# A change to a kernel

A Trainium2 kernel in raw Bass. Each change is traced through the code before it is run; then its result is given, and at the end why.

## The inputs

From the reference program:

~~~python
kernel_name = 'mk_pixart_resid_d1_seqx_r4_7ef65d'
~~~

The reference program's inputs, by name, type and shape:

~~~text
x: float32 [16, 128, 256]
ctx_1024: float32 [16, 128, 256]
cond_1024: float32 [16, 256]
L0_xcond_ln1_w: float32 [256]
L0_xcond_ln1_b: float32 [256]
L0_xcond_ln2_w: float32 [256]
L0_xcond_ln2_b: float32 [256]
L0_xcond_Wq: float32 [1024, 256]
L0_xcond_Wkv: float32 [2048, 256]
L0_xcond_Wo: float32 [256, 1024]
L0_ffn_router_DE: float32 [256, 8]
L0_ffn_w1_eDF: float32 [8, 256, 704]
L0_ffn_w3_eDF: float32 [8, 256, 704]
L0_ffn_w2_eFD: float32 [8, 704, 256]
L0_ffn_ws1_DF: float32 [256, 704]
L0_ffn_ws3_DF: float32 [256, 704]
L0_ffn_ws2_FD: float32 [704, 256]
~~~

## The kernel

This version passes the check below. Parts that the changes do not touch are left out, as marked.

~~~python
from contextlib import ExitStack
import concourse.bass as bass
from concourse import mybir
FP32 = mybir.dt.float32
FP32R = mybir.dt.float32r
I32 = mybir.dt.int32
ALU = mybir.AluOpType
ACT = mybir.ActivationFunctionType
AX = mybir.AxisListType
NB = 16
P = 128
D = 256
KD = D // 128
NH = 16
DH = 64
INNER = NH * DH
NP = NH // 2
KC = INNER // 128
KEYS = 2 * P
HP = NP // 2
LOOPS = (NB - 4) // 2
EPS = 1e-5
QSCALE = 1.0 / DH ** 0.5
NE = 8
F = 704
FT = (F + 127) // 128
FM = (FT - 1) * 128
FL = F - FM
TOK = NB * P
NT = TOK // P + NE - 1
DI = D + 1
NOBODY = 2.0 * TOK
GT = 512
NG = TOK // GT
AHEAD = GT // P
assert AHEAD + 2 * FT == NB
UNIT = [("q", 0, 0), ("k", 0, 0), ("k", 1, 0), ("v", 0, 0), ("v", 0, 1),
        ("q", 1, 0), ("k", 2, 0), ("k", 3, 0), ("v", 1, 0), ("v", 1, 1)]
NU = len(UNIT)
BANK = [0, 1, 2, 0, 1, 2, 0, 1, 2, 1]
OWN = [slice(0, DH), slice(DH, 2 * DH)]
LOS = sum(u[0] != "v" for u in UNIT)
KUNIT, QUNIT = ([k for k, u in enumerate(UNIT) if u[0] == kind] for kind in "kq")
def fwidth(f):
    return FL if f == FT - 1 else 128
def build(nc, a, out):
    ctx = ExitStack()
    with ctx:
        def dram(name, shape):
            return nc.dram_tensor(name, shape, FP32, kind="Internal").ap()
        def sb(name, shape, dt=FP32):
            return ctx.enter_context(nc.sbuf_tensor(name, shape, dt))
        mem = {
            "C": sb("C", [128, NB, DI]),
            "IDENT": sb("IDENT", [128, 128]),
            "WS13": [sb(f"WS13{p}", [128, KD, 2 * F], FP32R) for p in "HL"],
            "WS2": [sb(f"WS2{p}", [128, FT, D], FP32R) for p in "HL"],
            "RT": sb("RT", [128, KD, NE]),
            "PS": ctx.enter_context(nc.psum_tensor("PS", [128, 8, 512], FP32)),
# ... lines 60 to 64 left out
def attention_part(nc, a, mem):
    C, IDENT, PS, base = mem["C"], mem["IDENT"], mem["PS"], mem["base"]
    WS13, WS2 = mem["WS13"], mem["WS2"]
    ctx = ExitStack()
    with ctx:
        def sb(name, shape, dt=FP32):
            return ctx.enter_context(nc.sbuf_tensor(name, shape, dt))
        def sem(name):
            return ctx.enter_context(nc.semaphore(name))
        WQ = sb("WQ", [128, KD, INNER])
        STAGE = sb("STAGE", [128, 2, KD * INNER])
        WKVH = sb("WKVH", [128, KD, 2 * INNER], FP32R)
        WKVL = sb("WKVL", [128, KD, 2 * INNER], FP32R)
        WOH = sb("WOH", [128, KC, D], FP32R)
        WOL = sb("WOL", [128, KC, D], FP32R)
        LNP = sb("LNP", [128, 4, KD])
        COND = sb("COND", [128, KD, NB])
        LATA = sb("LATA", [128, KD, NB])
        LATC = sb("LATC", [128, KD, NB])
        AFF = sb("AFF", [128, 2, KD])
        CN = sb("CN", [128, D])
        XN = sb("XN", [128, D])
        ST = sb("ST", [128, 4, 6])
        MV = sb("MV", [128, 4, 2])
        VE = sb("VE", [128, 4])
        RS = sb("RS", [128, 4])
        MHALF = sb("MHALF", [128, 2])
        EPST = sb("EPST", [128, 2])
        RC = sb("RC", [128, D])
        RX = sb("RX", [128, D])
        RR = sb("RR", [128, D])
        X2 = sb("X2", [128, D])
        ZERO = sb("ZERO", [128, DI])
        KVF = [sb(f"KVF{i}", [128, KD, KEYS]) for i in range(2)]
        KVH = [sb(f"KVH{i}", [128, KD, KEYS], FP32R) for i in range(2)]
        KVL = [sb(f"KVL{i}", [128, KD, KEYS], FP32R) for i in range(2)]
        KT = sb("KT", [128, 2, NP, KEYS], FP32R)
        QT = sb("QT", [128, 2, NP, P], FP32R)
        QTL = sb("QTL", [128, 2, NP, P], FP32R)
        V = sb("V", [128, 2, INNER])
        PR = [sb(f"PR{i}", [128, 2, KEYS]) for i in range(2)]
        PT = [sb(f"PT{i}", [128, 4, P]) for i in range(2)]
        NMX = sb("NMX", [128, 2, 2])
        SUM = sb("SUM", [128, 2, 2])
        RINV = sb("RINV", [128, 2, 2])
        OTH = sb("OTH", [128, KC, P], FP32R)
        OTL = sb("OTL", [128, KC, P], FP32R)
        PROJ = [0, 1, 4]
        LG = [2, 3]
        PTB = 5
        OB = 6
        MISC = 7
# ... lines 117 to 119 left out
        d_wq = sem("d_wq")
        d_wk = sem("d_wk")
        d_wv = sem("d_wv")
        d_wo = sem("d_wo")
        d_w2 = sem("d_w2")
        d_w13 = [sem(f"d_w13_{k}") for k in range(KD)]
# ... lines 126 to 131 left out
        p_wo = sem("p_wo")
        p_woh = sem("p_woh")
        p_wsh = sem("p_wsh")
        p_wsl = sem("p_wsl")
        a_kv_hi = sem("a_kv_hi")
        v_kv_lo = sem("v_kv_lo")
        v_cond = sem("v_cond")
        v_aff = sem("v_aff")
        v_st = sem("v_st")
        v_mv = sem("v_mv")
        p_ve = sem("p_ve")
        p_rs = sem("p_rs")
        v_xn1 = sem("v_xn1")
# ... lines 145 to 177 left out
        def _(sp):
            def one(t, n):
                return t[n] if isinstance(n, int) else t[bass.ds(n, 1), :, :].rearrange("a p d -> (a p) d")
            def load_rows(n):
                if not isinstance(n, int) or n:
                    sp.wait_ge(v_xn1, n)
                sp.dma_start(RC[:, :], one(a["ctx"], n)).then_inc(d_rows, 16)
                sp.dma_start(RX[:, :], one(a["x"], n)).then_inc(d_rows, 16)
            def load_residual(n):
                if not isinstance(n, int) or n:
                    sp.wait_ge(v_res, n)
                sp.dma_start(RR[:, :], one(a["x"], n)).then_inc(d_rr, 16)
            load_rows(0)
            sp.dma_start(LNP[:, :, :], a["ln"]).then_inc(d_small, 16)
            sp.dma_start(COND[:, :, :], a["cond"]).then_inc(d_small, 16)
            sp.dma_start(WQ[:, :, :], a["wq_t"].rearrange("(k p) e -> p k e", p=128)).then_inc(d_wq, 16)
            wkv = a["wkv_t"].rearrange("(k p) e -> p k e", p=128)
            for half, done in ((0, d_wk), (1, d_wv)):
                sp.dma_start(STAGE[:, half, :].rearrange("p (k e) -> p k e", k=KD),
                             wkv[:, :, INNER * half:INNER * (half + 1)]).then_inc(done, 16)
            load_rows(1)
            load_residual(0)
            sp.wait_ge(v_kv_lo, 1)
            sp.dma_start(STAGE[:, 0, :].rearrange("p (k d) -> p k d", k=KC),
                         a["wo_t"].rearrange("(k p) d -> p k d", p=128)).then_inc(d_wo, 16)
            load_rows(2)
            sp.wait_ge(v_kv_lo, 2)
            load_w2(sp, STAGE[:, 1, 0:FT * D].rearrange("p (k d) -> p k d", k=FT), a["ws2"], a["ws2_last"], d_w2)
            sp.dma_start(mem["RT"][:, :, :], a["router"].rearrange("(k p) e -> p k e", p=128)).then_inc(d_rt, 16)
            sp.wait_ge(p_const, 4)
            for t in range(NT):
                sp.dma_start(mem["xs"][t * P:(t + 1) * P, :], ZERO[:, :]).then_inc(d_zero, 16)
            def load_w13(k):
                sp.dma_start(STAGE[:, k, 0:2 * F], a["ws13"][:, k, :]).then_inc(d_w13[k], 16)
            def store_sum(n):
                sp.wait_ge(v_res, n + 1)
                dst = base[P * n:P * (n + 1), :] if isinstance(n, int) else base[bass.ds(n * P, P), :]
                sp.dma_start(dst, X2[:, :]).then_inc(d_x1, 16)
            with sp.Fori(1, NB - 2) as n:
                load_rows(n + 2)
                load_residual(n)
                store_sum(n - 1)
            sp.wait_ge(p_wo, 1)
            load_w13(0)
            for n in (NB - 2, NB - 1):
                load_residual(n)
                store_sum(n - 1)
            sp.wait_ge(p_wsl, 1)
            load_w13(1)
            store_sum(NB - 1)
            sp.wait_ge(d_zero, 16 * NT)
            sp.wait_ge(d_rt, 16)
            sp.wait_ge(d_x1, 16 * NB)
        @block.gpsimd
        def _(pool):
            pool.memset(MHALF[:, :], -0.5).then_inc(p_const, 1)
            pool.memset(ZERO[:, 0:D], 0.0).then_inc(p_const, 1)
            pool.memset(ZERO[:, D:DI], NOBODY).then_inc(p_const, 1)
            pool.memset(EPST[:, :], EPS).then_inc(p_const, 1)
            pool.memset(IDENT[:, :], 0.0).then_inc(p_ident, 1)
# ... lines 238 to 240 left out
            pool.wait_ge(p_const, 4)
            def rstd(lo, n, var_ready, ve_sem, done, count):
                pool.wait_ge(var_ready, count)
                pool.tensor_tensor(VE[:, lo:lo + n], MV[:, lo:lo + n, 1], EPST[:, 0:n], ALU.add).then_inc(ve_sem, 1)
                pool.wait_ge(ve_sem, count)
                pool.tensor_tensor(RS[:, lo:lo + n], VE[:, lo:lo + n], MHALF[:, 0:n], ALU.pow).then_inc(done, 1)
            def kv_lo(n, par):
                pool.wait_ge(a_kvh, n + 1)
                pool.tensor_tensor(KVL[par][:, :, :], KVF[par][:, :, :], KVH[par][:, :, :].bitcast(FP32),
                                   ALU.subtract).then_inc(p_kvl, 1)
            def norms(n):
                rstd(0, 2, v_mv, p_ve, p_rs, n + 1)
                rstd(2, 1, v_mv2, p_ve2, p_rs2, n + 1)
            def normalise(b, j):
                pool.wait_ge(v_rinv, NP * b + j + 1)
                pr = PR[j % 2][:, 1, :]
                pool.tensor_tensor(pr, pr, RINV[:, j % 2, 1:2].to_broadcast([128, KEYS]), ALU.mult).then_inc(p_pr, 1)
            def batch(b, par, first=False, following=True, norm=True):
                for j in range(NP):
                    if j == 4 and following:
                        kv_lo(b + 1, 1 - par)
                    if j == 4 and norm:
                        rstd(0, 2, v_mv, p_ve, p_rs, b + 3)
                    if j == 5 and norm:
                        rstd(2, 1, v_mv2, p_ve2, p_rs2, b + 3)
                    normalise(b, j)
                    if j == NP - 1 and not first:
                        rstd(3, 1, v_mv3, p_ve3, p_rs3, b)
            def split(hi, lo, src, hi_done, lo_done, n):
                pool.tensor_copy(hi, src).then_inc(hi_done, 1)
                pool.wait_ge(hi_done, n)
                return pool.tensor_tensor(lo, src, hi.bitcast(FP32), ALU.subtract)
            norms(0)
            kv_lo(0, 0)
            norms(1)
            pool.wait_ge(d_wo, 16)
            split(WOH[:, :, :], WOL[:, :, :], STAGE[:, 0, :].rearrange("p (k d) -> p k d", k=KC), p_woh, p_wo, 1)\
                .then_inc(p_wo, 1)
            batch(0, 0, first=True)
            with pool.Fori(0, LOOPS) as i:
                batch(2 * i + 1, 1)
                batch(2 * i + 2, 0)
            batch(NB - 3, 1)
            pool.wait_ge(d_w2, 32)
            w2 = STAGE[:, 1, 0:FT * D].rearrange("p (k d) -> p k d", k=FT)
            split(WS2[0][:, 0:FT - 1, :], WS2[1][:, 0:FT - 1, :], w2[:, 0:FT - 1, :], p_wsh, p_wsl, 1)
            split(WS2[0][0:FL, FT - 1, :], WS2[1][0:FL, FT - 1, :], w2[0:FL, FT - 1, :], p_wsh, p_wsl, 2)\
                .then_inc(p_wsl, 1)
            batch(NB - 2, 0, norm=False)
            pool.wait_ge(d_w13[0], 16)
            split(WS13[0][:, 0, :], WS13[1][:, 0, :], STAGE[:, 0, 0:2 * F], p_wsh, p_wsl, 3).then_inc(p_wsl, 1)
            batch(NB - 1, 1, following=False, norm=False)
            pool.wait_ge(d_w13[1], 16)
            split(WS13[0][:, 1, :], WS13[1][:, 1, :], STAGE[:, 1, 0:2 * F], p_wsh, p_wsl, 4).then_inc(p_wsl, 1)
            rstd(3, 1, v_mv3, p_ve3, p_rs3, NB)
        def row(t, b):
            return t[:, b, 0:D] if isinstance(b, int) else t[:, bass.ds(b, 1), 0:D].rearrange("p a d -> p (a d)")
        def col(t, b):
            return t[:, :, b] if isinstance(b, int) else t[:, :, bass.ds(b, 1)].rearrange("p k a -> p (k a)")
        @block.scalar
        def _(act):
            def kv_hi(n, par):
                act.wait_ge(v_kvf, n + 1)
                act.activation(KVH[par][:, :, :], KVF[par][:, :, :], ACT.Copy).then_inc(a_kvh, 1)
            def unit(n, k):
                kind, i, tile = UNIT[k]
                act.wait_ge(t_unit, NU * n + k + 1)
                src = PS[:, PROJ[BANK[k]], :]
                later = not isinstance(n, int) or n > 0
                if kind == "q":
                    if later:
                        act.wait_ge(t_lg, NP * (n - 1) + HP * (i + 1))
                    part = slice(HP * i, HP * (i + 1))
                    for own in range(2):
                        last = act.activation(QT[OWN[own], own, part, :],
                                              src[OWN[own], :].rearrange("p (j q) -> p j q", j=HP),
                                              ACT.Copy, scale=QSCALE)
                    last.then_inc(a_unit, 1)
                elif kind == "k":
                    if later:
                        act.wait_ge(t_lg, NP * (n - 1) + 2 * (i + 1))
                    for own in range(2):
                        last = act.activation(KT[OWN[own], own, 2 * i:2 * i + 2, :],
                                              src[OWN[own], :].rearrange("p (j q) -> p j q", j=2), ACT.Copy)
                    last.then_inc(a_unit, 1)
                else:
                    if later:
                        act.wait_ge(t_pv, NP * (n - 1) + HP * (i + 1))
                    act.activation(V[:, tile, 512 * i:512 * (i + 1)], src, ACT.Copy).then_inc(a_unit, 1)
            def twice(n, k):
                kind, i, _ = UNIT[k]
                if kind == "q":
                    act.wait_ge(a_unit, NU * n + k + 1)
                    part = slice(HP * i, HP * (i + 1))
                    for own in range(2):
                        act.dma_start(QT[OWN[1 - own], own, part, :].bitcast(FP32), QT[OWN[own], own, part, :].bitcast(FP32))\
                           .then_inc(d_twice, 16)
            def exps(b, j):
                for h in range(2):
                    if h == 0:
                        act.wait_ge(v_mx, NP * b + j + 1)
                        if not (isinstance(b, int) and NP * b + j < 2):
                            act.wait_ge(t_pt, NP * b + j - 1)
                    act.activation(PR[j % 2][:, h, :], PS[:, LG[j % 2], KEYS * h:KEYS * (h + 1)], ACT.Exp, bias=NMX[:, j % 2, h:h + 1],
                                   accum_out=SUM[:, j % 2, h:h + 1]).then_inc(a_exp, 1)
            def copy_pt(b, j):
                act.wait_ge(t_pt, NP * b + j + 1)
                if not (isinstance(b, int) and NP * b + j < 2):
                    act.wait_ge(t_pv, NP * b + j - 1)
                act.activation(PT[j % 2][:, :, :], PS[:, PTB, :].rearrange("p (c q) -> p c q", c=4),
                               ACT.Copy).then_inc(a_pt, 1)
            def o_hi(b, half):
                act.wait_ge(t_pv, NP * b + HP * (half + 1))
                if half == 0 and not (isinstance(b, int) and b == 0):
                    act.wait_ge(t_wo, b)
                act.activation(OTH[:, HP * half:HP * half + HP, :], PS[:, OB, :].rearrange("p (j q) -> p j q", j=HP),
                               ACT.Copy).then_inc(a_oh, 1)
            def batch(b, par, first=False, last=False):
                for j in range(NP):
                    exps(b, j)
                    for n, k in filler(b, j - 1, last, False):
                        twice(n, k)
                    if j == 3 and not last:
                        kv_hi(b + 1, 1 - par)
                    for n, k in filler(b, j, last, False):
                        unit(n, k)
                    if j == 1 and not first:
                        o_hi(b - 1, 1)
                    if j == HP + 1:
                        o_hi(b, 0)
                    for n, k in filler(b, j, last, True):
                        unit(n, k)
                    if not first or j > 0:
                        copy_pt(*at(b, j - 1))
            for half, ready in ((0, d_wk), (1, d_wv)):
                act.wait_ge(ready, 16)
                act.activation(WKVH[:, :, INNER * half:INNER * (half + 1)],
                               STAGE[:, half, :].rearrange("p (k e) -> p k e", k=KD), ACT.Copy).then_inc(a_kv_hi, 1)
                if half == 0:
                    kv_hi(0, 0)
                    unit(0, 0)
                    twice(0, 0)
            for k in range(1, NU // 2):
                unit(0, k)
            batch(0, 0, first=True)
            with act.Fori(0, LOOPS) as i:
                batch(2 * i + 1, 1)
                batch(2 * i + 2, 0)
            batch(NB - 3, 1)
            batch(NB - 2, 0)
# ... lines 391 to 394 left out
        def _(dve):
            def norm_stats(n):
                dve.wait_ge(d_rows, 32 * (n + 1))
                dve.bn_stats(ST[:, 0, :], RC[:, :])
                dve.bn_stats(ST[:, 1, :], RX[:, :]).then_inc(v_st, 1)
                dve.wait_ge(v_st, n + 1)
                dve.nop(nofuse=True)
                dve.bn_aggr(MV[:, 0, :], ST[:, 0, :])
                dve.bn_aggr(MV[:, 1, :], ST[:, 1, :]).then_inc(v_mv, 1)
            def norm_rows(n, guard=True):
                dve.wait_ge(p_rs, n + 1)
                if guard:
                    dve.wait_ge(t_in, n)
                dve.tensor_scalar(CN[:, :], RC[:, :], MV[:, 0, 0:1], RS[:, 0:1], ALU.subtract, ALU.mult)
                dve.tensor_scalar(XN[:, :], RX[:, :], MV[:, 1, 0:1], RS[:, 1:2], ALU.subtract, ALU.mult)\
                   .then_inc(v_xn1, 1)
                dve.wait_ge(v_xn1, n + 1)
                dve.bn_stats(ST[:, 2, :], XN[:, :]).then_inc(v_st2, 1)
                dve.wait_ge(v_st2, n + 1)
                dve.nop(nofuse=True)
                dve.bn_aggr(MV[:, 2, :], ST[:, 2, :]).then_inc(v_mv2, 1)
            def norm_again(n):
                dve.tensor_copy(AFF[:, 0, :], col(LATA, n))
                dve.tensor_copy(AFF[:, 1, :], col(LATC, n)).then_inc(v_aff, 1)
                dve.wait_ge(p_rs2, n + 1)
                dve.tensor_scalar(XN[:, :], XN[:, :], MV[:, 2, 0:1], RS[:, 2:3], ALU.subtract, ALU.mult)\
                   .then_inc(v_xn, 1)
            def modulate(n, par):
                dve.wait_ge(t_in, n + 1)
                dve.wait_ge(v_aff, n + 1)
                if not isinstance(n, int) or n > 1:
                    dve.wait_ge(p_kvl, n - 1)
                for k in range(KD):
                    src = PS[:, MISC, KEYS * k:KEYS * (k + 1)]
                    dve.tensor_scalar(KVF[par][:, k, 0:P], src[:, 0:P], LNP[:, 0, k:k + 1], LNP[:, 1, k:k + 1],
                                      ALU.mult, ALU.add)
                    last = dve.tensor_scalar(KVF[par][:, k, P:KEYS], src[:, P:KEYS], AFF[:, 0, k:k + 1],
                                             AFF[:, 1, k:k + 1], ALU.mult, ALU.add)
                last.then_inc(v_kvf, 1)
            def unit_lo(n, k):
                kind, i, _ = UNIT[k]
                src = PS[:, PROJ[BANK[k]], :]
                dve.wait_ge(a_unit, NU * n + k + 1)
                if kind == "q":
                    part = slice(HP * i, HP * (i + 1))
                    for own in range(2):
                        last = dve.scalar_tensor_tensor(
                            QTL[OWN[own], own, part, :], src[OWN[own], :].rearrange("p (j q) -> p j q", j=HP), QSCALE,
                            QT[OWN[own], own, part, :].bitcast(FP32), ALU.mult, ALU.subtract)
                    last.then_inc(v_unit, 1)
                elif kind == "k":
                    part = slice(2 * i, 2 * i + 2)
                    for own in range(2):
                        last = dve.tensor_tensor(KT[OWN[1 - own], own, part, :],
                                                 src[OWN[own], :].rearrange("p (j q) -> p j q", j=2),
                                                 KT[OWN[own], own, part, :].bitcast(FP32), ALU.subtract)
                    last.then_inc(v_unit, 1)
            def row_max(b, j):
                dve.wait_ge(t_lg, NP * b + j + 1)
                if not (isinstance(b, int) and NP * b + j < 2):
                    dve.wait_ge(a_exp, 2 * (NP * b + j - 1))
                dve.tensor_reduce(NMX[:, j % 2, :], PS[:, LG[j % 2], :].rearrange("p (h k) -> p h k", h=2), AX.X,
                                  ALU.max, negate=True)\
                   .then_inc(v_mx, 1)
            def normalise(b, j):
                n = NP * b + j + 1
                dve.wait_ge(a_exp, 2 * n)
                dve.reciprocal(RINV[:, j % 2, :], SUM[:, j % 2, :]).then_inc(v_rinv, 1)
                dve.wait_ge(v_rinv, n)
                dve.tensor_scalar(PR[j % 2][:, 0, :], PR[j % 2][:, 0, :], RINV[:, j % 2, 0:1], None, ALU.mult)\
                   .then_inc(v_pr, 1)
            def o_lo(b, half):
                dve.wait_ge(a_oh, 2 * b + half + 1)
                lo, hi = HP * half, HP * half + HP
                dve.tensor_tensor(OTL[:, lo:hi, :], PS[:, OB, :].rearrange("p (j q) -> p j q", j=HP),
                                  OTH[:, lo:hi, :].bitcast(FP32), ALU.subtract).then_inc(v_ol, 1)
            def residual(b):
                dve.wait_ge(t_wo, b + 1)
# ... lines 473 to 481 left out
            def expert_input(b):
                dve.wait_ge(p_rs3, b + 1)
                dve.tensor_scalar(row(C, b), X2[:, :], MV[:, 3, 0:1], RS[:, 3:4], ALU.subtract, ALU.mult)\
                   .then_inc(v_x2, 1)
            def batch(b, par, first=False, following=True, norm=True):
                for j in range(NP):
                    row_max(b, j)
                    for n, k in late_lo(b, j - 1, not following):
                        unit_lo(n, k)
                    if j == 2 and following:
                        modulate(b + 1, 1 - par)
                    if norm and j in (3, 4, 6):
                        {3: norm_stats, 4: norm_rows, 6: norm_again}[j](b + 2)
                    if j == 7 and not first:
                        residual(b - 1)
                    normalise(b, j)
                    for n, k in early_lo(b, j, not following):
                        unit_lo(n, k)
                    if j == 1 and not first:
                        o_lo(b - 1, 1)
                    if j == HP + 1:
                        o_lo(b, 0)
                    if j == 7 and not first:
                        expert_input(b - 1)
# ... lines 506 to 512 left out
            dve.wait_ge(d_small, 16 * 2)
            dve.tensor_scalar(LATA[:, :, :], COND[:, :, :], 1.0, None, ALU.add).then_inc(v_cond, 1)
            dve.wait_ge(v_cond, 1)
            for k in range(KD):
                dve.tensor_scalar(LATC[:, k, :], LATA[:, k, :], LNP[:, 3, k:k + 1], None, ALU.mult).then_inc(v_cond, 1)
            dve.wait_ge(v_cond, 3)
            for k in range(KD):
                dve.tensor_scalar(LATA[:, k, :], LATA[:, k, :], LNP[:, 2, k:k + 1], None, ALU.mult)
            dve.tensor_tensor(LATC[:, :, :], LATC[:, :, :], COND[:, :, :], ALU.add).then_inc(v_cond, 1)
            dve.wait_ge(v_cond, 4)
            norm_rows(0, guard=False)
            norm_again(0)
            modulate(0, 0)
            for half in range(2):
                dve.wait_ge(a_kv_hi, half + 1)
                part = slice(INNER * half, INNER * (half + 1))
                dve.tensor_tensor(WKVL[:, :, part], STAGE[:, half, :].rearrange("p (k e) -> p k e", k=KD),
                                  WKVH[:, :, part].bitcast(FP32), ALU.subtract).then_inc(v_kv_lo, 1)
                if half == 0:
                    unit_lo(0, 0)
            for k in range(1, NU // 2):
                unit_lo(0, k)
            norm_stats(1)
            norm_rows(1)
            norm_again(1)
            batch(0, 0, first=True)
            with dve.Fori(0, LOOPS) as i:
                batch(2 * i + 1, 1)
                batch(2 * i + 2, 0)
            batch(NB - 3, 1)
            batch(NB - 2, 0, norm=False)
# ... lines 544 to 548 left out
        def _(pe):
            def transpose_inputs(n):
                pe.wait_ge(v_xn, n + 1)
                for k in range(KD):
                    for i, src in enumerate((CN, XN)):
                        last = pe.transpose(PS[:, MISC, KEYS * k + P * i:KEYS * k + P * (i + 1)],
                                            src[:, 128 * k:128 * (k + 1)], IDENT[:, :])
                last.then_inc(t_in, 1)
            def split3(dst, stat, mov, steps, begin=True, end=True):
                todo = [(k, s, m) for k in steps for s, m in ((0, 0), (0, 1), (1, 0))]
                for n, (k, s, m) in enumerate(todo):
                    last = pe.matmul(dst, stat(s, k), mov(m, k), start=begin and n == 0,
                                     stop=end and n == len(todo) - 1)
                return last
            wkv = (WKVH, WKVL)
            oT = (OTH, OTL)
            wo = (WOH, WOL)
            def unit(n, k, par):
                kind, i, tile = UNIT[k]
                kv = (KVH[par], KVL[par])
                dst = PS[:, PROJ[BANK[k]], :]
                pk = max(i for i in range(k - NU, k) if BANK[i % NU] == BANK[k])
                if pk >= 0 or not isinstance(n, int) or n > 0:
                    before, pk = (n, pk) if pk >= 0 else (n - 1, pk + NU)
                    if UNIT[pk][0] == "v":
                        pe.wait_ge(a_unit, NU * before + pk + 1)
                    else:
                        pe.wait_ge(v_unit, lo_count(before, pk))
                if kind == "q":
                    if i == 0:
                        pe.wait_ge(v_kvf, n + 1)
                    for j in range(HP):
                        e = 128 * (HP * i + j)
                        for c in range(KD):
                            last = pe.matmul(dst[:, P * j:P * (j + 1)], WQ[:, c, e:e + 128], KVF[par][:, c, P:KEYS],
                                             start=c == 0, stop=c == KD - 1)
                elif kind == "k":
                    if i == 0:
                        pe.wait_ge(a_kvh, n + 1)
                        pe.wait_ge(p_kvl, n + 1)
                    for j in range(2):
                        e = 128 * (2 * i + j)
                        last = split3(dst[:, KEYS * j:KEYS * (j + 1)], lambda s, c: wkv[s][:, c, e:e + 128],
                                      lambda m, c: kv[m][:, c, :], range(KD))
                else:
                    e = INNER + 512 * i
                    last = split3(dst, lambda s, c: kv[s][:, c, P * tile:P * (tile + 1)],
                                  lambda m, c: wkv[m][:, c, e:e + 512], range(KD))
                last.then_inc(t_unit, 1)
# ... lines 598 to 618 left out
            def times_v(b, j):
                pe.wait_ge(a_unit, NU * b + (NU if j >= HP else NU // 2))
                pe.wait_ge(a_pt, NP * b + j + 1)
                if j % HP == 0 and not (isinstance(b, int) and b == 0 and j == 0):
# ... lines 623 to 629 left out
                last.then_inc(t_pv, 1)
            def output_projection(b, half):
                pe.wait_ge(v_ol, 2 * b + 2)
                pe.wait_ge(v_kvf, min(b + 3, NB) if isinstance(b, int) else b + 3)
                last = split3(PS[:, MISC, 0:D], lambda s, c: oT[s][:, c, :], lambda m, c: wo[m][:, c, :],
                              range(HP * half, HP * half + HP), begin=half == 0, end=half == 1)
                if half == 1:
                    last.then_inc(t_wo, 1)
            def batch(b, par, first=False, last=False):
                for j in range(NP):
                    logits(b, j)
                    if j == 2 and not last:
                        transpose_inputs(b + 1)
                    if j == HP + 1 and not first:
                        output_projection(b - 1, 1)
                    for n, k in filler(b, j, last, False):
                        unit(n, k, par if k >= NU // 2 else 1 - par)
                    if not first or j > 1:
                        times_v(*at(b, j - 2))
                    if j == 3 and not first:
                        output_projection(b - 1, 0)
                    for n, k in filler(b, j, last, True):
                        unit(n, k, par if k >= NU // 2 else 1 - par)
                    if not first or j > 0:
                        transpose_probs(*at(b, j - 1))
            pe.wait_ge(p_ident, 2)
            transpose_inputs(0)
            pe.wait_ge(d_wq, 16)
            for k in range(NU // 2):
                if k == 1:
                    pe.wait_ge(v_kv_lo, 1)
                if k == 3:
                    pe.wait_ge(v_kv_lo, 2)
                unit(0, k, 0)
            pe.wait_ge(v_zeros, 2)
            batch(0, 0, first=True)
            pe.wait_ge(p_wo, 1)
            with pe.Fori(0, LOOPS) as i:
                batch(2 * i + 1, 1)
                batch(2 * i + 2, 0)
            batch(NB - 3, 1)
            batch(NB - 2, 0)
            batch(NB - 1, 1, last=True)
# ... lines 673 to 677 left out
def filler(b, j, last, behind):
    if j < 0:
        ks = []
    elif last:
        ks = [] if behind or j > 4 else [NU // 2 + j]
    else:
        ks = ({1: [7], 5: [11], 6: [13]} if behind else {0: [5], 1: [6], 2: [8], 3: [9], 4: [10], 6: [12], 7: [14]})\
            .get(j, [])
    return [(b, k) if k < NU else (b + 1, k - NU) for k in ks]
def early_lo(b, j, last):
    return [(n, k) for n, k in filler(b, j, last, False) if UNIT[k][0] == "k"]
def late_lo(b, j, last):
    return [(n, k) for n, k in filler(b, j, last, False) if UNIT[k][0] == "q"] + filler(b, j, last, True)
def at(b, j):
    return (b, j) if j >= 0 else (b - 1, NP + j)
def between(f):
    return range(AHEAD + 2 * f, AHEAD + 2 * f + 2) if f >= 0 else range(0)
def lo_count(n, k):
    return LOS * n + sum(UNIT[i][0] != "v" for i in range(k + 1))
def load_w2(sp, dst, tiles, last, done):
    sp.dma_start(dst[:, 0:FT - 1, :], tiles).then_inc(done, 16)
    sp.dma_start(dst[0:FL, FT - 1, :], last).then_inc(done, 16)
def experts_part(nc, a, mem, out):
    C, IDENT, PS, RT = mem["C"], mem["IDENT"], mem["PS"], mem["RT"]
    WS13, WS2, xs, base = mem["WS13"], mem["WS2"], mem["xs"], mem["base"]
    ctx = ExitStack()
    with ctx:
        def sb(name, shape, dt=FP32):
            return ctx.enter_context(nc.sbuf_tensor(name, shape, dt))
        def sem(name):
            return ctx.enter_context(nc.semaphore(name))
        X = sb("X", [128, NB, D])
        W13 = [sb(f"W13_{i}", [128, KD, 2 * F]) for i in range(2)]
        W2 = [sb(f"W2_{i}", [128, FT, D]) for i in range(2)]
        XTF = [sb(f"XTF{i}", [128, KD, P]) for i in range(2)]
        XT = [sb(f"XT{p}", [128, KD, TOK], FP32R) for p in "HL"]
        MIDF = [sb(f"MIDF{i}", [128, GT]) for i in range(2)]
        MID = [sb(f"MID{p}", [128, FT, GT], FP32R) for p in "HL"]
        SC = sb("SC", [128, NB, NE])
        BEST = sb("BEST", [128, NB])
        ONE = sb("ONE", [128, NB, NE])
        CAND = sb("CAND", [128, NB, NE])
        IDX = sb("IDX", [128, NB])
        IOTA_I = sb("IOTA_I", [128, NE + NE * NB + NT * NE + NB], I32)
        IOTA = sb("IOTA", [128, NE + NE * NB + NT * NE + NB])
        UPPER = sb("UPPER", [128, 128])
        ONES = sb("ONES", [128, 128])
        GATE = sb("GATE", [128, NB])
        RANK = sb("RANK", [128, NB, NE])
        CNT = [sb(f"CNT{i}", [128, NB + 1, NE]) for i in range(2)]
        NTE = sb("NTE", [128, NE])
        HIT = sb("HIT", [128, NE, NB])
        ENDT = sb("ENDT", [128, NE + 1])
        OWN = sb("OWN", [128, NT, NE])
        ETF = sb("ETF", [128, NT])
        ETI = sb("ETI", [1, NT], I32)
        POSF = sb("POSF", [128, NB])
        POSI = sb("POSI", [128, NB], I32)
        XS = [sb(f"XS{i}", [128, DI]) for i in range(2)]
        WHO = sb("WHO", [128, NT], I32)
        XST = [sb(f"XST{i}", [128, KD, P]) for i in range(2)]
        SIL = sb("SIL", [128, FT * P])
        MRT = [sb(f"MRT{i}", [128, FT * P]) for i in range(2)]
        YS = [sb(f"YS{i}", [128, D]) for i in range(2)]
        BASE = [sb(f"BASE{i}", [128, D]) for i in range(2)]
        TRB = [0, 1]
        RTB = 2
        HB = [(3, 4), (5, 6)]
        OUTB = [7, 0]
        EH = [0, 3]
        EX = 6
        EY = 7
# ... lines 750 to 773 left out
        d_w13 = [sem(f"d_w13{i}") for i in range(2)]
        d_w2 = [sem(f"d_w2{i}") for i in range(2)]
# ... lines 776 to 788 left out
        def hidden_of(par):
            return PS[:, EH[par]:EH[par] + 3, :].rearrange("p b f -> p (b f)")
        def lhs13(w, k, i):
            lo = FM if i == 2 * (FT - 1) else 128 * i if i < FT - 1 else F + FL + 128 * (i - FT + 1)
            return w[:, k, lo:lo + 128]
        def tile_rows(t, n):
            return t[n * P:(n + 1) * P, :] if isinstance(n, int) else t[bass.ds(n * P, P), :]
        @block.sync
        def _(sp):
            def expert_of(t):
                return sp.value_load(ETI[0:1, t:t + 1] if isinstance(t, int) else ETI[0:1, bass.ds(t, 1)],
                                     min_val=0, max_val=NE - 1)
            def load_hidden(t, par, first=False):
                e = expert_of(t)
                if not first:
                    sp.wait_ge(t_eh, t - 1)
                sp.dma_start(W13[par][:, :, :], a["w13"][bass.ds(e, 1), :, :, :].rearrange("a p k f -> p (a k) f"))\
                  .then_inc(d_w13[par], 16)
            def load_output(t, par, first=False):
                e = expert_of(t)
                if not first:
                    sp.wait_ge(t_ey, t - 1)
                load_w2(sp, W2[par], a["w2"][bass.ds(e, 1), :, :, :].rearrange("a p k d -> p (a k) d"),
                        a["w2_last"][bass.ds(e, 1), :, :].rearrange("a p d -> (a p) d"), d_w2[par])
            sp.dma_start(X[:, :, :], base.rearrange("(b p) d -> p b d", p=P)).then_inc(d_x, 16)
            sp.wait_ge(v_et, 1)
            for t in range(2):
                load_hidden(t, t, first=True)
                load_output(t, t, first=True)
            sp.wait_ge(d_sc, 16 * NB)
            for t in range(2):
                sp.dma_start(XS[t][:, :], tile_rows(xs, t)).then_inc(d_xs[t], 16)
            for g in range(NG):
                sp.wait_ge(v_so, 4 * (g + 1))
                sp.dma_start(base[GT * g:GT * (g + 1), :].rearrange("(b p) d -> p b d", p=P),
                             X[:, 4 * g:4 * (g + 1), :]).then_inc(d_bs, 16)
            load_hidden(2, 0)
            with sp.Fori(1, (NT - 1) // 2) as i:
                load_hidden(2 * i + 1, 1)
                load_output(2 * i, 0)
                load_hidden(2 * i + 2, 0)
                load_output(2 * i + 1, 1)
            load_output(NT - 1, 0)
            sp.wait_ge(d_bs, 16 * NG)
        @block.gpsimd
        def _(pool):
            pool.iota(IOTA_I[:, 0:NE], pattern=[[1, NE]], base=0, channel_multiplier=0).then_inc(p_iota, 1)
            pool.iota(IOTA_I[:, NE:NE + NE * NB], pattern=[[0, NE], [P, NB]], base=0, channel_multiplier=0)\
                .then_inc(p_iota, 1)
            pool.iota(IOTA_I[:, NE + NE * NB:NE + NE * NB + NT * NE], pattern=[[1, NT], [0, NE]], base=0,
                      channel_multiplier=0).then_inc(p_iota, 1)
            pool.iota(IOTA_I[:, NE + NE * NB + NT * NE:], pattern=[[P, NB]], base=0, channel_multiplier=1)\
                .then_inc(p_iota, 1)
            pool.memset(ONES[:, :], 1.0).then_inc(p_mask, 1)
            pool.wait_ge(p_mask, 1)
            pool.affine_select(out=UPPER[:, :], in_=ONES[:, :], compare_op=ALU.is_gt, fill=0.0,
                               base=0, pattern=[[1, 128]], channel_multiplier=-1).then_inc(p_mask, 1)
            def x_lo(t, par):
                pool.wait_ge(a_xth, t + 1)
                dst = XT[1][:, :, t * P:(t + 1) * P] if isinstance(t, int) else XT[1][:, :, bass.ds(t * P, P)]
                hi = XT[0][:, :, t * P:(t + 1) * P] if isinstance(t, int) else XT[0][:, :, bass.ds(t * P, P)]
                pool.tensor_tensor(dst, XTF[par][:, :, :], hi.bitcast(FP32), ALU.subtract).then_inc(p_xtl, 1)
            with pool.Fori(0, NB // 2) as i:
                x_lo(2 * i, 0)
                x_lo(2 * i + 1, 1)
            pool.wait_ge(v_gate, 1)
            for b in range(NB):
                pool.tensor_scalar(C[:, b, 0:D], C[:, b, 0:D], GATE[:, b:b + 1], None, ALU.mult).then_inc(p_xg, 1)
            pool.wait_ge(v_pos, 1)
            for b in range(NB):
                pool.wait_ge(p_xg, b + 1)
                pool.indirect_dma_start(out=xs, out_offset=bass.IndirectOffsetOnAxis(ap=POSI[:, b:b + 1], axis=0),
                                        in_=C[:, b, :], in_offset=None).then_inc(d_sc, 16)
            for par in range(2):
                pool.memset(BASE[par][:, :], 0.0).then_inc(v_zero, 1)
            pool.wait_ge(v_zero, 2)
            pool.wait_ge(d_bs, 16 * NG)
            def gather_base(t):
                pool.wait_ge(a_who, t + 1)
                if t >= 2:
                    pool.wait_ge(v_ey, t - 1)
                pool.indirect_dma_start(out=BASE[t % 2][:, :], out_offset=None, in_=base,
                                        in_offset=bass.IndirectOffsetOnAxis(ap=WHO[:, t:t + 1], axis=0),
                                        bounds_check=TOK - 1, oob_is_err=False).then_inc(d_base[t % 2], 16)
            gather_base(0)
            for t in range(NT):
                if t + 1 < NT:
                    gather_base(t + 1)
                pool.wait_ge(v_ey, t + 1)
                pool.indirect_dma_start(out=out, out_offset=bass.IndirectOffsetOnAxis(ap=WHO[:, t:t + 1], axis=0),
                                        in_=YS[t % 2][:, :], in_offset=None,
                                        bounds_check=TOK - 1, oob_is_err=False).then_inc(d_y[t % 2], 16)
            for par in range(2):
                pool.wait_ge(d_y[par], 16 * ((NT + 1 - par) // 2))
        @block.scalar
        def _(act):
# ... lines 885 to 925 left out
            def routed_act(t, par, copy_next):
# ... lines 927 to 933 left out
                act.activation(SIL[:, 0:FM], h[:, 0:FM], ACT.Silu)
                act.activation(SIL[0:FL, FM:FM + P], h[0:FL, 2 * FM:2 * FM + P], ACT.Silu).then_inc(a_es, 1)
            copy_x(0, 0, free=False)
            routed_act(0, 0, True)
# ... lines 938 to 945 left out
        def _(dve):
            done = [0]
            def step(ins):
                done[0] += 1
                ins.then_inc(v_rt, 1)
                dve.wait_ge(v_rt, done[0])
            def over_tiles(t):
                return t.rearrange("p (a e) -> p a e", a=1).to_broadcast([128, NB, NE])
# ... lines 954 to 1005 left out
            def hidden(g, f):
                n = FT * g + f
                w = fwidth(f)
                dve.wait_ge(a_sil, n + 1)
                gate = PS[:, HB[f % 2][1], :] if w == 128 else PS[FL:2 * FL, HB[f % 2][0], :]
                dve.tensor_tensor(MIDF[f % 2][0:w, :], gate, SIL[0:w, 0:GT], ALU.mult)\
                   .then_inc(v_mid, 1)
            def add_shared(g, q):
                dve.wait_ge(t_so, 4 * g + q + 1)
                b = 4 * g + q
                row = X[:, b, :] if isinstance(b, int) else X[:, bass.ds(b, 1), :].rearrange("p a d -> p (a d)")
                dve.tensor_tensor(row, PS[:, OUTB[q % 2], 0:D], row, ALU.add).then_inc(v_so, 1)
            def mid_lo(g, f):
                dve.wait_ge(a_midh, FT * g + f + 1)
                w = fwidth(f)
                dve.tensor_tensor(MID[1][0:w, f, :], MIDF[f % 2][0:w, :], MID[0][0:w, f, :].bitcast(FP32),
                                  ALU.subtract).then_inc(v_midl, 1)
# ... lines 1023 to 1041 left out
            def gate_hidden(t, par):
                dve.wait_ge(a_es, t + 1)
                if not (isinstance(t, int) and t < 2):
                    dve.wait_ge(t_ey, t - 1)
                h = hidden_of(par)
                dve.tensor_tensor(MRT[par][:, 0:FM], h[:, FM:2 * FM], SIL[:, 0:FM], ALU.mult)
                dve.tensor_tensor(MRT[par][0:FL, FM:FM + P], h[FL:2 * FL, 2 * FM:2 * FM + P], SIL[0:FL, FM:FM + P],
                                  ALU.mult).then_inc(v_em, 1)
            def output(t, par, n):
                dve.wait_ge(t_ey, t + 1)
                dve.wait_ge(d_base[par], 16 * (n + 1))
                if not (isinstance(t, int) and t < 2):
                    dve.wait_ge(d_y[par], 16 * n)
                dve.tensor_tensor(YS[par][:, :], PS[:, EY, 0:D], BASE[par][:, :], ALU.add).then_inc(v_ey, 1)
# ... lines 1056 to 1067 left out
            def tr_x(t, par, free=True):
                if free:
                    pe.wait_ge(a_xtf, t - 1)
                for k in range(KD):
                    src = C[:, t, 128 * k:128 * (k + 1)] if isinstance(t, int) else \
                        C[:, bass.ds(t, 1), 128 * k:128 * (k + 1)].rearrange("p a d -> p (a d)")
                    last = pe.transpose(PS[:, TRB[par], P * k:P * (k + 1)], src, IDENT[:, :])
                last.then_inc(t_xt, 1)
            def score(t, par):
                pe.wait_ge(a_xtf, t + 1)
                dst = PS[:, RTB, NE * t:NE * (t + 1)]
                for k in range(KD):
                    last = pe.matmul(dst, XTF[par][:, k, :], RT[:, k, :], start=k == 0, stop=k == KD - 1)
                last.then_inc(t_sc, 1)
# ... lines 1082 to 1086 left out
            def split3(dst, stat, mov, steps):
                todo = [(k, s, m) for k in range(steps) for s, m in ((0, 0), (0, 1), (1, 0))]
                for n, (k, s, m) in enumerate(todo):
                    last = pe.matmul(dst, stat(s, k), mov(m, k), start=n == 0, stop=n == len(todo) - 1)
                return last
# ... lines 1092 to 1170 left out
            def routed(t, par, following=True):
                if following:
                    ex(t + 1, 1 - par)
                eh(t, par)
                ey(t - 1, 1 - par)
# ... lines 1176 to 1185 left out
def kernel(x, ctx_1024, cond_1024, L0_xcond_ln1_w, L0_xcond_ln1_b, L0_xcond_ln2_w, L0_xcond_ln2_b, L0_xcond_Wq,
# ... lines 1187 to 1191 left out
    def on_partitions(v):
        v = np.asarray(v)
        return np.moveaxis(v.reshape(v.shape[:-1] + (KD, 128)), -1, 0)
    def hidden_columns(w1, w3):
        w1, w3 = np.asarray(w1), np.asarray(w3)
        w = np.concatenate([w1, w3[..., FM:], w3[..., :FM]], axis=-1)
        return np.swapaxes(w.reshape(w.shape[:-2] + (KD, 128, 2 * F)), -3, -2)
    def hidden_rows(w2):
        w2 = np.asarray(w2)
        return np.swapaxes(w2[..., :FM, :].reshape(w2.shape[:-2] + (FT - 1, 128, D)), -3, -2), w2[..., FM:, :]
    w2, w2_last = hidden_rows(L0_ffn_w2_eFD)
# ... lines 1203 to 1212 left out
    for name, value in given.items():
        value = np.ascontiguousarray(value)
        arrays[f"in_{name}"] = value
        aps[name] = nc.dram_tensor(f"in_{name}", value.shape, mybir.dt.from_np(value.dtype), kind="ExternalInput").ap()
    result = nc.dram_tensor("out_x", (NB, P, D), FP32, kind="ExternalOutput").ap()
# ... lines 1218 to 1221 left out
~~~

## The check

Each version is built for the chip and then run in the instruction-level simulator with its race detector on. The run must end, and the outputs must be finite and agree with the reference within bounds. A version can fail by a data race, a semaphore race, a deadlock, NaN or inf, wrong values, a read of memory that it has not written, or a refusal by the build. The simulator fills memory that was never written with NaN and refuses most reads of bytes that still belong to an earlier tile.

## Change 1, to the kernel above

~~~diff
--- before.py
+++ after.py
@@ -217,12 +217,12 @@
                 load_rows(n + 2)
                 load_residual(n)
                 store_sum(n - 1)
-            sp.wait_ge(p_wo, 1)
+            sp.wait_ge(p_wo, KC)
             load_w13(0)
             for n in (NB - 2, NB - 1):
                 load_residual(n)
                 store_sum(n - 1)
-            sp.wait_ge(p_wsl, 1)
+            sp.wait_ge(p_wsl, FT)
             load_w13(1)
             store_sum(NB - 1)
             sp.wait_ge(d_zero, 16 * NT)
@@ -255,7 +255,7 @@
                 pool.wait_ge(v_rinv, NP * b + j + 1)
                 pr = PR[j % 2][:, 1, :]
                 pool.tensor_tensor(pr, pr, RINV[:, j % 2, 1:2].to_broadcast([128, KEYS]), ALU.mult).then_inc(p_pr, 1)
-            def batch(b, par, first=False, following=True, norm=True):
+            def batch(b, par, first=False, following=True, norm=True, between=None):
                 for j in range(NP):
                     if j == 4 and following:
                         kv_lo(b + 1, 1 - par)
@@ -263,35 +263,46 @@
                         rstd(0, 2, v_mv, p_ve, p_rs, b + 3)
                     if j == 5 and norm:
                         rstd(2, 1, v_mv2, p_ve2, p_rs2, b + 3)
-                    normalise(b, j)
                     if j == NP - 1 and not first:
                         rstd(3, 1, v_mv3, p_ve3, p_rs3, b)
-            def split(hi, lo, src, hi_done, lo_done, n):
+                    normalise(b, j)
+                    if between:
+                        between(j)
+            def split(hi, lo, src, hi_done, n):
                 pool.tensor_copy(hi, src).then_inc(hi_done, 1)
                 pool.wait_ge(hi_done, n)
                 return pool.tensor_tensor(lo, src, hi.bitcast(FP32), ALU.subtract)
+            def split_wo(j):
+                assert KC == NP
+                if j == 0:
+                    pool.wait_ge(d_wo, 16)
+                split(WOH[:, j, :], WOL[:, j, :], STAGE[:, 0, D * j:D * (j + 1)], p_woh, j + 1).then_inc(p_wo, 1)
+            def split_w2(j):
+                if j == 0:
+                    pool.wait_ge(d_w2, 32)
+                if j < FT:
+                    w = fwidth(j)
+                    split(WS2[0][0:w, j, :], WS2[1][0:w, j, :], STAGE[0:w, 1, D * j:D * (j + 1)], p_wsh, j + 1)\
+                        .then_inc(p_wsl, 1)
+            def split_w13(k):
+                def part(j):
+                    if j == 0:
+                        pool.wait_ge(d_w13[k], 16)
+                    w = 2 * F // NP
+                    cols = slice(w * j, w * (j + 1))
+                    split(WS13[0][:, k, cols], WS13[1][:, k, cols], STAGE[:, k, cols], p_wsh, FT + NP * k + j + 1)\
+                        .then_inc(p_wsl, 1)
+                return part
             norms(0)
             kv_lo(0, 0)
             norms(1)
-            pool.wait_ge(d_wo, 16)
-            split(WOH[:, :, :], WOL[:, :, :], STAGE[:, 0, :].rearrange("p (k d) -> p k d", k=KC), p_woh, p_wo, 1)\
-                .then_inc(p_wo, 1)
-            batch(0, 0, first=True)
+            batch(0, 0, first=True, between=split_wo)
             with pool.Fori(0, LOOPS) as i:
                 batch(2 * i + 1, 1)
                 batch(2 * i + 2, 0)
-            batch(NB - 3, 1)
-            pool.wait_ge(d_w2, 32)
-            w2 = STAGE[:, 1, 0:FT * D].rearrange("p (k d) -> p k d", k=FT)
-            split(WS2[0][:, 0:FT - 1, :], WS2[1][:, 0:FT - 1, :], w2[:, 0:FT - 1, :], p_wsh, p_wsl, 1)
-            split(WS2[0][0:FL, FT - 1, :], WS2[1][0:FL, FT - 1, :], w2[0:FL, FT - 1, :], p_wsh, p_wsl, 2)\
-                .then_inc(p_wsl, 1)
-            batch(NB - 2, 0, norm=False)
-            pool.wait_ge(d_w13[0], 16)
-            split(WS13[0][:, 0, :], WS13[1][:, 0, :], STAGE[:, 0, 0:2 * F], p_wsh, p_wsl, 3).then_inc(p_wsl, 1)
-            batch(NB - 1, 1, following=False, norm=False)
-            pool.wait_ge(d_w13[1], 16)
-            split(WS13[0][:, 1, :], WS13[1][:, 1, :], STAGE[:, 1, 0:2 * F], p_wsh, p_wsl, 4).then_inc(p_wsl, 1)
+            batch(NB - 3, 1, between=split_w2)
+            batch(NB - 2, 0, norm=False, between=split_w13(0))
+            batch(NB - 1, 1, following=False, norm=False, between=split_w13(1))
             rstd(3, 1, v_mv3, p_ve3, p_rs3, NB)
         def row(t, b):
             return t[:, b, 0:D] if isinstance(b, int) else t[:, bass.ds(b, 1), 0:D].rearrange("p a d -> p (a d)")
@@ -663,7 +674,7 @@
                 unit(0, k, 0)
             pe.wait_ge(v_zeros, 2)
             batch(0, 0, first=True)
-            pe.wait_ge(p_wo, 1)
+            pe.wait_ge(p_wo, KC)
             with pe.Fori(0, LOOPS) as i:
                 batch(2 * i + 1, 1)
                 batch(2 * i + 2, 0)
~~~

### Trace

1. The diff, in order.
 - SP waits: `sp.wait_ge(p_wo, 1)` becomes `KC`, and `sp.wait_ge(p_wsl, 1)` becomes `FT`. They guard loads into STAGE halves 0 and 1.
 - Pool `batch` gains `between`, called after each `normalise(b, j)`, and `rstd(3, ...)` moves ahead of `normalise` at j = 7.
 - `split` loses `lo_done`. `split_wo`, `split_w2` and `split_w13` cut the splits into slices (WOH/WOL, WS2, WS13; semaphores p_woh, p_wo, p_wsh, p_wsl; waits on d_wo, d_w2, d_w13).
 - The block-sized splits leave the gaps between batches. Slices go into batches 0, 13, 14 and 15.
 - PE: `pe.wait_ge(p_wo, 1)` becomes `KC`.

2. Constants. INNER = 1024, KC = 8, NP = 8, HP = 4, NB = 16, LOOPS = 6. F = 704 gives FT = 6, FM = 640, FL = 64. `assert KC == NP` holds. The loop covers batches 1 to 12, followed by 13, 14 and 15.

3. Slices of WO. For j = 0, 3, 7 the source columns are 0:256, 768:1024 and 1792:2048 of STAGE half 0. The load's "p (k d)" view with d = 256 puts slice k there, so the bytes match. p_woh is waited at j + 1 = 1..8, and p_wo ends at 8 = KC. Each slice adds one, so the full count covers all eight, and each low part follows its p_woh wait. PE reads WOH/WOL first in batch 1 (`output_projection(b - 1, 0)` at j == 3), behind `pe.wait_ge(p_wo, KC)`.

4. Does `d_wo` arrive while Pool sits in batch 0? SP sends it after `sp.wait_ge(v_kv_lo, 1)`, and DVE raises v_kv_lo in its prologue, before `batch(0, 0, first=True)`. Neither needs Pool's batch 0. That wait is met.

5. Slices of W2. j = 0..5 read `STAGE[0:w, 1, D * j:D * (j + 1)]`, with w = 128 except 64 at j = 5; `load_w2` wrote the last tile on `0:FL` only, so no unwritten partition is read. p_wsh runs 1..6 and p_wsl reaches 6 = FT. `d_w2` reaches 32 from two early DMAs, sent after v_kv_lo 2.

6. Slices of W13. w = 1408 // 8 = 176, and 8 * 176 = 1408, so all columns are covered. p_wsh targets are 7..14 for k = 0 and 15..22 for k = 1, following FT = 6 with no gap. Operands are SBUF FP32 and FP32R on Pool, with no PSUM access. Adjacent slices are disjoint, and each hi slice is behind a wait before its subtraction reads it.

7. Moved `rstd(3, ...)`. At j = 7 of batch b Pool waits v_mv3 = b before `normalise(b, 7)`. Could DVE need `normalise(b, 7)` from Pool first? DVE's order is `residual(b - 1)`, then its own `normalise`, then `expert_input(b - 1)`. The residual body is partly left out, but its printed wait is `t_wo` at b, raised by PE at j = 5 of batch b, before slot 7. The move makes no cycle, and p_rs3 still precedes `expert_input`.

8. The `d_w13[0]` wait in batch 14. Pool waits right after `normalise(14, 0)`. SP's `sp.Fori(1, NB - 2)` ends with n = 13: `load_rows(15)` waits v_xn1 at 15, `load_residual(13)` waits v_res at 13, and `store_sum(12)` waits v_res at 13. v_xn1 at 15 comes from `norm_rows(14)` in batch 12; v_res at 13 comes from `residual(12)` in DVE batch 13, j = 7. Pool finishes batch 13 without needing this load, so SP goes on to p_wo = 8 (long since met) and sends `load_w13(0)`. Batch 14 can proceed.

9. The `d_w13[1]` wait in batch 15. Formerly Pool waited after all of `batch(NB - 1, ...)`. Now `split_w13(1)` waits at j = 0, right after `normalise(15, 0)`. When does SP send `load_w13(1)`? After `load_w13(0)` it runs `for n in (NB - 2, NB - 1)`: n = 14 waits v_res at 14 twice; n = 15 waits v_res at 15 in `load_residual(15)` and again in `store_sum(14)`. Only then come `sp.wait_ge(p_wsl, FT)` and `load_w13(1)`.

10. Who raises v_res to 15? Matching `store_sum(n)`, which waits n + 1 and stores X2, it is `residual(14)`. DVE calls `residual(b - 1)` at j == 7 of batch 15, behind `dve.wait_ge(t_wo, b + 1)` with that function's b = 14, so t_wo = 15. PE raises t_wo to 15 in `output_projection(14, 1)`, at j = HP + 1 = 5 of batch 15.

11. Can PE reach slot 5 with Pool held at slot 0? At slot 2 PE runs `transpose_probs(15, 1)`, and at slots 3 and 4 `transpose_probs(15, 2)` and `(15, 3)`, which transpose PR. Half 1 of each PR is normalised only by Pool's `normalise`, which signals p_pr. The body of `transpose_probs` is left out, but no other printed line waits on p_pr, and a transpose not held by it would race with Pool's write to PR in the passing code. With `normalise(15, 1)` never issued, p_pr stays at 8 * 15 + 1 = 121 and slot 2's transpose needs 122. PE stops there.

12. The ring is closed. Pool at batch 15 j = 0 waits d_w13[1]; SP waits v_res = 15 before that DMA; DVE waits for t_wo = 15 (or earlier for logits); PE waits for p_pr = 122 from Pool. Could another DMA raise d_w13[1]? `load_w13(1)` is the only line that does. Could p_wsl matter? It is already at 14 after batch 14, so the SP block is v_res alone. This Pool program order holds on every schedule, because Pool's queue is strict FIFO by the Trainium skill's PSUM page.

13. Remaining place: the parameter `between` hides the module function of that name only inside Pool's `batch`, which does not call the module one.

14. Weighing: slicing, counts and layouts all agree, and the moved `rstd` is harmless. The fault is the early d_w13[1] wait, certain on every schedule once batch 15 starts and not dependent on data. The forecast is that the kernel stops in batch 15 with Pool, SP, DVE and PE waiting on one another, before any output is written.

Verdict before the run: it deadlocks (chance of passing: 4 in 100).

### Result

The version deadlocked.

~~~text
DeadlockException: Deadlock detected!
simulate(): machine quiescent with 17 timeline(s) still parked — deadlock:
  core 0 I-1165: parked on SemWait { wait: SyncWait { sync_type: semaphore, id: 148, ant_name: Some("t_pt"), wait_mode: sem_ge_imm, wait_value: Some(122), wait_reg: None }, receive_overhead_ns: 4 }
  core 0 I-135: parked on SemWait { wait: SyncWait { sync_type: semaphore, id: 154, ant_name: Some("v_res"), wait_mode: sem_ge_imm, wait_value: Some(15), wait_reg: None }, receive_overhead_ns: 0 }
  core 0 I-2060: parked on SemWait { wait: SyncWait { sync_type: semaphore, id: 142, ant_name: Some("t_lg"), wait_mode: sem_ge_imm, wait_value: Some(124), wait_reg: None }, receive_overhead_ns: 11 }
  core 0 I-3875: parked on SemWait { wait: SyncWait { sync_type: semaphore, id: 147, ant_name: Some("p_pr"), wait_mode: sem_ge_imm, wait_value: Some(122), wait_reg: None }, receive_overhead_ns: 12 }
  core 0 I-440: parked on SemWait { wait: SyncWait { sync_type: semaphore, id: 109, ant_name: Some("d_w13_1"), wait_mode: sem_ge_imm, wait_value: Some(16), wait_reg: None }, receive_overhead_ns: 35 }
[cut]
~~~

## Trying a fix

Steps 9 to 12 found it: Pool's `d_w13_1` 16, SP's `v_res` 15 and PE's `p_pr` 122 close their ring; the list is cut. The load must precede the residual waits, keeping slice 0 in place. The other `between` waits are met earlier.

~~~diff
--- before.py
+++ after.py
@@ -220,9 +220,9 @@
             sp.wait_ge(p_wo, KC)
             load_w13(0)
+            sp.wait_ge(p_wsl, FT)
+            load_w13(1)
             for n in (NB - 2, NB - 1):
                 load_residual(n)
                 store_sum(n - 1)
-            sp.wait_ge(p_wsl, FT)
-            load_w13(1)
             store_sum(NB - 1)
             sp.wait_ge(d_zero, 16 * NT)
~~~

`p_wsl` reaches FT at slot 5 of Pool's batch 13, which needs nothing SP sends later, so both loads go out before the `v_res` waits at 14 and 15. STAGE half 1 stays guarded, since the count covers all six W2 slices. Residual loads now queue behind that wait, but `load_residual(14)` needs batch 14 anyway. The remaining risk is a fault in batch 15 or the experts that the stop hid; it weighs little. Chance of passing: 90 in 100.

The patched version passed the check.

The pass confirms that the early load breaks the ring and that batch 15 hid no further fault the check sees; the patched version was not run on a chip. It cures the fault and gives up nothing of the slicing: SP's earlier `p_wsl` wait is met in batch 13, before v_res can reach 14. Of SP's residual waits at 14 and 15 only those at v_res 15 had to follow the load: v_res reaches 14 by `residual(13)` in batch 14, which needs nothing that Pool does after its wait for `d_w13[1]`. Waiting for `d_w13[1]` after Pool's last `normalise` would also do, but loses the interleaving of that half of WS13.

## Why change 1 failed

The rule comes from the code: a wait must not precede, on its own queue, work that its increment depends on. Before the change Pool waited for `d_w13[1]` only after the whole of `batch(NB - 1, ...)`, so v_res could reach 15.

A chip would hang too (not run): the waits are real semaphore waits in engine programs, and the Trainium skill's hang page lists unsatisfiable waits as a cause.

The trace in hindsight. Steps 9 to 12 decided it, and the message bears them out.

Step 12 left DVE's stop open between t_wo and "earlier for logits"; the parked t_lg 124, which `row_max(15, 3)` needs, settles it. The step did not list ACT, parked on t_pt 122.

Step 11 inferred the p_pr wait in the left-out `transpose_probs`, and step 10 the v_res increment in the left-out part of `residual`. The message shows a p_pr wait at 122 and v_res short of 15. Step 7 also rested on `residual`; the failing run got through its moved `rstd` in batches 1 to 14, and the patched version in batch 15 too.

To carry over. When a wait moves earlier on its queue, trace every wait that the raising queue meets before the increment, and check that none needs, directly or through other engines, work that the waiting engine does after the moved wait.
